# Causal attention, projection, layer norms and gated feed-forward on eight cores

A Trainium2 kernel in raw Bass for eight cores, and a series of changes to it. Each change is traced through the code, then its result is given.

`Prog` collects one instruction list per engine. Each list entry carries tickets, pairs of a semaphore and a count, and `emit` turns them into `wait_ge` calls on that engine's queue; every vector and scalar op adds 1 to `ve` or `se`, and every DMA adds 16 to its named semaphore. Chunks of `x` pass through the two buffers `xch[0]` and `xch[1]` while the tensor engine forms keys, values and queries, and `stage` with `fold` sums four weight groups through the `stg` buffers. Row tiles 3 to 0 and then 7 to 4 go through `scores`, `softmax`, `values`, `project` and a layer norm, after which the gate, up and down matmuls and a second norm write `outd`. SBUF buffers share fixed offsets and eight PSUM banks are reused by hand: `bf[bk]` holds the ticket of the last reader of a bank, and the first matmul or transpose of a reuse waits on it.

## The inputs

The reference program's inputs, by name, type and shape, before any split over the cores:

~~~text
L0_attn_x: float32 [2, 4096, 2048]
L0_attn_WQ: float32 [2048, 2048]
L0_attn_bQ: float32 [2048]
L0_attn_WK: float32 [512, 2048]
L0_attn_bK: float32 [512]
L0_attn_WV: float32 [512, 2048]
L0_attn_bV: float32 [512]
L0_attn_proj: float32 [2048, 2048]
L0_ffn_gate_w: float32 [5632, 2048]
L0_ffn_up_w: float32 [5632, 2048]
L0_ffn_down_w: float32 [2048, 5632]
L0_ffn_gate_s: float32 [5632]
L0_ffn_up_s: float32 [5632]
L0_ffn_down_s: float32 [2048]
~~~

## The kernel

This version passes the check below.

~~~python
import math
import numpy as np
import ml_dtypes
import concourse.bass as bass
import concourse.mybir as mybir
from concourse.bass_utils import run_bass_kernel_spmd
F32 = mybir.dt.float32
BF16 = mybir.dt.bfloat16
AF = mybir.ActivationFunctionType
OP = mybir.AluOpType
AX = mybir.AxisListType
D = 2048
CT = 16
DQ = 512
T = 4096
NQ = 1024
NT = 8
IT = 44
HI = 6
EPS = 1e-5
RSQ = math.sqrt(128.0)
NEG = -1.0e30
BASE = 16512
KB = 1024
class Prog:
    def __init__(self, nc):
        self.nc = nc
        self.sems = {}
        self.cnt = {}
        self.q = {"sync": [], "gpsimd": [], "scalar": [], "tensor": [], "vector": []}
        self.own = {"tensor": "pe", "vector": "ve", "scalar": "se", "gpsimd": "ge"}
    def sem(self, name):
        if name not in self.sems:
            self.sems[name] = self.nc.alloc_semaphore(name)
            self.cnt[name] = 0
        return name
    def op(self, eng, fn, waits=(), inc=True):
        name = self.sem(self.own[eng]) if inc else None
        self.q[eng].append((fn, [w for w in waits if w is not None], name, 1))
        if not inc:
            return None
        self.cnt[name] += 1
        return (name, self.cnt[name])
    def pe(self, fn, waits=(), inc=False):
        return self.op("tensor", fn, waits, inc)
    def ve(self, fn, waits=(), inc=True):
        return self.op("vector", fn, waits, inc)
    def se(self, fn, waits=(), inc=True):
        return self.op("scalar", fn, waits, inc)
    def dma(self, eng, fn, sem, waits=()):
        name = self.sem(sem)
        self.q[eng].append((fn, [w for w in waits if w is not None], name, 16))
        self.cnt[name] += 16
        return (name, self.cnt[name])
    def wait(self, eng, waits):
        self.q[eng].append((None, [w for w in waits if w is not None], None, 0))
    def emit(self):
        with self.nc.Block() as blk:
            for eng, items in self.q.items():
                def body(e, items=items):
                    seen = {}
                    for fn, waits, name, k in items:
                        for s, v in waits:
                            if seen.get(s, 0) < v:
                                e.wait_ge(self.sems[s], v)
                                seen[s] = v
                        if fn is not None:
                            ins = fn(e)
                            if name is not None:
                                ins.then_inc(self.sems[name], k)
                start = {"sync": blk.sync, "gpsimd": blk.gpsimd, "scalar": blk.scalar,
                                 "tensor": blk.tensor, "vector": blk.vector}[eng]
                start(body)
def build_program():
    nc = bass.Bass("TRN2", target_bir_lowering=False)
    def din(name, shape, dt=F32):
        return nc.dram_tensor(name, shape, dt, kind="ExternalInput").ap()
    xT = din("xT", [NT, 128, CT, 512])
    xq = din("xq", [NT, 128, D])
    wkd = din("wkd", [128, CT, DQ])
    wknd = din("wknd", [128, 4, D])
    wvd = din("wvd", [128, CT, DQ])
    wqd = din("wqd", [CT, 128, 4, DQ])
    prd = din("prd", [4, 4, 128, 4, 512])
    gud = din("gud", [IT, 128, 2, CT, 128])
    dnd = din("dnd", [4, 11, 128, 4, 512])
    bkd = din("bkd", [128, 4])
    bqd = din("bqd", [128, 4, 4])
    bqr = din("bqr", [4, DQ])
    bvr = din("bvr", [1, DQ])
    gsd = din("gsd", [128, IT])
    usd = din("usd", [128, IT])
    dsd = din("dsd", [1, D])
    mskd = din("mskd", [128, 512], BF16)
    idbd = din("idbd", [128, 128], BF16)
    outd = nc.dram_tensor("outd", [NQ, D], F32, kind="ExternalOutput").ap()
    x1fd = nc.dram_tensor("x1fd", [NQ, D], F32, kind="Internal").ap()
    out_r = outd.rearrange("(q p) o -> q p o", p=128)
    x1f_r = x1fd.rearrange("(q p) o -> q p o", p=128)
    x1f_c = x1fd.rearrange("(q p) o -> p q o", p=128)
    def sb(name, shape, dt, kb):
        return nc.alloc_sbuf_tensor_at(name, [128] + shape, dt, offset=BASE + int(kb * KB))
    kT = [sb("kT%d" % j, [4, 512], BF16, 80 + 8 * j) for j in range(HI)]
    vv = [sb("vv%d" % j, [4, 512], BF16, kb) for j, kb in enumerate((84, 92, 100, 108, 116, 124, 16, 20))]
    wkn = sb("wkn", [4, D], BF16, 0)
    qw = sb("qw", [CT, 256], BF16, 24)
    wk = sb("wk", [CT, DQ], BF16, 0)
    wv = sb("wv", [CT, DQ], BF16, 64)
    wqs = sb("wqs", [CT, DQ], BF16, 152)
    xown = sb("xown", [CT, 512], BF16, 16)
    xown4 = [sb("xown4", [CT, 128], BF16, 192), sb("xown5", [CT, 128], BF16, 196)]
    xch = [sb("xch0", [CT, 512], BF16, 32), sb("xch1", [CT, 512], BF16, 48)]
    stg = [sb("stg%d" % i, [4, 512], F32, 168 + 8 * i) for i in range(3)]
    pjs = sb("pjs", [4, D], BF16, 128)
    qT = sb("qT", [4, NQ], BF16, 144)
    qn = sb("qn", [DQ], BF16, 205)
    LSC = sb("lsc", [4, 512], F32, 24)
    LPP = [sb("lpp0", [4, 512], BF16, 184), sb("lpp1", [3, 512], BF16, 188)]
    LZN = sb("lzn", [512], BF16, 191)
    USC = sb("usc_", [8, 512], F32, 152)
    UPP = sb("upp", [8, 512], BF16, 184)
    UZN = sb("uzn", [512], BF16, 78)
    x1b = sb("x1b", [D], BF16, 74)
    y1 = [sb("y1%d" % i, [D], F32, kb) for i, kb in enumerate((168, 176, 152, 160))]
    pt = [sb("pt%d" % i, [4, 128], BF16, 192 + i) for i in range(4)]
    zT = [sb("zT%d" % i, [4, 128], BF16, 196 + i) for i in range(4)]
    x1T = [sb("x1T0", [CT, 512], BF16, 0), sb("x1T1", [CT, 512], BF16, 16)]
    gu = [sb("gu%d" % i, [2, CT, 128], BF16, 32 + 8 * i) for i in range(4)]
    hT = [sb("hT0", [IT, 512], BF16, 64), sb("hT1", [IT, 512], BF16, 108)]
    dT = [sb("dT%d" % i, [4, 512], BF16, 152 + 4 * i) for i in range(8)]
    sil = [sb("sil%d" % i, [512], F32, 200 + 2 * i) for i in range(2)]
    y2 = sb("y2", [NT, D], F32, 0)
    x1r = sb("x1r", [NT, 512], F32, 184)
    dsb = [sb("dsb0", [512], F32, 200), sb("dsb1", [512], F32, 202)]
    bvb = sb("bvb", [DQ], F32, 200)
    bqb = sb("bqb", [DQ], F32, 202)
    msk = sb("msk", [512], BF16, 204)
    o = 206.0
    def small(name, shape, dt=F32, size=4):
        nonlocal o
        t = sb(name, shape, dt, o)
        o += -(-math.prod(shape) * size // 32) * 32 / KB
        return t
    gsc = small("gsc", [IT])
    usc = small("usc", [IT])
    bkc = small("bkc", [4])
    bkh = small("bkh", [4, 2], BF16, 2)
    qb = small("qb", [2])
    bqc = small("bqc", [4])
    bq16 = small("bq16", [4, 4])
    idb = small("idb", [128], BF16, 2)
    mx = small("mx", [2, 8])
    nmx = small("nmx", [NT])
    sm = small("sm", [NT, 2])
    rec = small("rec", [NT])
    st = small("st", [2, 4, 6])
    mv = small("mv", [2, 2])
    ve_ = small("vpe", [2])
    lnv = small("lnv", [2])
    rstd = small("rstd", [2])
    st2 = sb("st2", [NT, 4, 6], F32, 204)
    mv2 = sb("mv2", [NT, 2], F32, 205)
    lv2 = sb("lv2", [NT, 3], F32, 205.25)
    assert o <= 207.8
    bank = [nc.alloc_psum_tensor("pb%d" % i, [128, 512], F32) for i in range(8)]
    bankb = [b[:].bitcast(BF16) for b in bank]
    P = Prog(nc)
    bf = [None] * 8
    t_wk, t_wv = [None] * CT, [None] * CT
    t_x = [[None] * CT for _ in range(NT)]
    def load_piece(dst, src, lo, hi, sem, table, waits=()):
        tk = P.dma("gpsimd", lambda e: e.dma_start(out=dst[:, lo:hi, :], in_=src[:, lo:hi, :]),
                   sem, waits)
        for ct in range(lo, hi):
            table[ct] = tk
    def load_x(j, waits):
        for p in range(4):
            load_piece(xch[j % 2], xT[j], 4 * p, 4 * p + 4, "x%d_%d" % (j % 2, p), t_x[j],
                       waits if p == 0 else ())
    cuts0 = [0, 1, 2, 4, 6, 8, 10, 12, 14, 16]
    for p, (lo, hi) in enumerate(zip(cuts0, cuts0[1:])):
        load_piece(wk, wkd, lo, hi, "wk%d" % p, t_wk)
        load_piece(xch[0], xT[0], lo, hi, "xa%d" % p, t_x[0])
        load_piece(wv, wvd, lo, hi, "wv%d" % p, t_wv)
    load_x(1, [t_x[0][12]])
    t_c = {}
    def const(nm, dst, src, waits=()):
        t_c[nm] = P.dma("sync", lambda e: e.dma_start(out=dst, in_=src), "c_" + nm, waits)
    const("bkc", bkc[:], bkd)
    const("bq16", bq16[:], bqd, [t_x[0][4]])
    for nm, dst, src in (("idb", idb[:], idbd), ("msk", msk[:], mskd), ("gsc", gsc[:], gsd),
                         ("usc", usc[:], usd), ("bvb", bvb[:], bvr.broadcast_to([128, DQ]))):
        const(nm, dst, src)
    const("bqr", stg[0][:], bqr.unsqueeze(0).broadcast_to([128, 4, DQ]), [t_x[1][15]])
    t_bqc = P.ve(lambda e: e.tensor_reduce(bqc[:], bq16[:], axis=AX.X, op=OP.add), [t_c["bq16"]])
    t_stg = [None, None, None]
    t_wq, t_pj = [None] * CT, [None] * 16
    fold_q = []
    def stage(src, table, i, dst, b, gate=None):
        tl = P.dma("sync", lambda e: e.dma_start(out=stg[b][:], in_=src), "stg%d" % b,
                   [t_stg[b], gate])
        fold_q.append((b, tl, table, i, dst))
    def fold():
        b, tl, table, i, dst = fold_q.pop(0)
        t1 = P.ve(lambda e: e.tensor_add(stg[b][:, 0:2, :], stg[b][:, 0:2, :], stg[b][:, 2:4, :]),
                  [tl])
        t_stg[b] = table[i] = P.ve(
            lambda e: e.tensor_add(dst, stg[b][:, 0, :], stg[b][:, 1, :]), [t1])
        return b
    n_wq = n_pj = 0
    def stage_wq(b, gate=None):
        nonlocal n_wq
        i = n_wq
        n_wq += 1
        stage(wqd[i], t_wq, i, wqs[:, i, :], b, gate)
    def stage_pj(b):
        nonlocal n_pj
        i = n_pj
        n_pj += 1
        g, c = i % 4, i // 4
        stage(prd[g, c], t_pj, i, pjs[:, g, c * 512:(c + 1) * 512], b)
    def folds_wq(n):
        for _ in range(n):
            b = fold()
            if n_wq < CT:
                stage_wq(b)
            else:
                stage_pj(b)
    def folds_pj(n):
        for _ in range(n):
            b = fold()
            if n_pj < 16 and not (b == 2 and n_pj >= 6):
                stage_pj(b)
    t_kT = [[None] * 4 for _ in range(NT)]
    t_vv = [None] * 32
    t_own = [None] * 6
    t_qT = [None] * NT
    t_kv = [None] * NT
    def evac_k(j, dq, bk, tm):
        t_kT[j][dq] = bf[bk] = P.se(lambda e: e.activation(
            out=kT[j][:, dq, :], in_=bank[bk][:], func=AF.Identity,
            bias=bkc[:, dq:dq + 1]), [tm, t_c["bkc"]])
    def evac_v(j, sv, bk, tm):
        t_vv[j * 4 + sv] = bf[bk] = P.ve(lambda e: e.tensor_add(
            vv[j][:, sv, :], bank[bk][:], bvb[:]), [tm, t_c["bvb"]])
    def mm_k(j, dq, ct, bk, waits, inc):
        return P.pe(lambda e: e.matmul(
            bank[bk][:], wk[:, ct, dq * 128:(dq + 1) * 128], xch[j % 2][:, ct, :],
            start=(ct == 0), stop=(ct == CT - 1)), waits, inc)
    def mm_v(j, sv, ct, bk, waits, inc):
        return P.pe(lambda e: e.matmul(
            bank[bk][:], xch[j % 2][:, ct, sv * 128:(sv + 1) * 128], wv[:, ct, :],
            start=(ct == 0), stop=(ct == CT - 1)), waits, inc)
    def k_group(j, dq, bk):
        for ct in range(CT):
            tm = mm_k(j, dq, ct, bk, [t_x[j][ct], bf[bk] if ct == 0 else None], ct == CT - 1)
        evac_k(j, dq, bk, tm)
    def v_group(j, sv, bk):
        for ct in range(CT):
            tm = mm_v(j, sv, ct, bk, [t_wv[ct], t_x[j][ct], bf[bk] if ct == 0 else None], ct == CT - 1)
        evac_v(j, sv, bk, tm)
        t_kv[j] = tm
    def k_outer(j):
        for ct in range(CT):
            for dq in range(4):
                tm = mm_k(j, dq, ct, dq, [t_x[j][ct], bf[dq] if ct == 0 else None], ct == CT - 1)
                if ct == CT - 1:
                    evac_k(j, dq, dq, tm)
    def own_copy(j):
        dst = xown[:, :, j * 128:(j + 1) * 128] if j < 4 else xown4[j - 4][:]
        t_own[j] = P.ve(lambda e: e.tensor_copy(dst, xch[j % 2][:, :, 0:128]),
                        [t_x[j][ct] for ct in range(CT)])
    def kv_first():
        for ct in range(CT):
            last = ct == CT - 1
            for dq in range(4):
                tm = mm_k(0, dq, ct, dq, [t_wk[ct], t_x[0][ct]], last)
                if last:
                    evac_k(0, dq, dq, tm)
            for sv in range(4):
                tm = mm_v(0, sv, ct, 4 + sv, [t_wv[ct]], last)
                if last:
                    evac_v(0, sv, 4 + sv, tm)
        t_kv[0] = tm
        own_copy(0)
    def q_batch():
        for ct in range(CT):
            for dq in range(4):
                tm = P.pe(lambda e, ct=ct, dq=dq: e.matmul(
                    bank[dq][:], wqs[:, ct, dq * 128:(dq + 1) * 128], xown[:, ct, :],
                    start=(ct == 0), stop=(ct == CT - 1)),
                    [t_wq[ct], t_own[3], bf[dq]] if ct == 0 else [t_wq[ct]], ct == CT - 1)
                if ct == CT - 1:
                    t_qT[0] = bf[dq] = P.se(lambda e, dq=dq: e.activation(
                        out=qT[:, dq, 0:512], in_=bank[dq][:], func=AF.Identity,
                        bias=bqc[:, dq:dq + 1]), [tm, t_bqc])
        for i in range(1, 4):
            t_qT[i] = t_qT[0]
    t_qn = [None] * NT
    t_qn_free = None
    t_bqb = None
    def q_tile(i, bk):
        src = xown4[i - 4][:] if i < 6 else xch[i % 2][:, :, 0:128]
        for ct in range(CT):
            tm = P.pe(lambda e, ct=ct: e.matmul(
                bank[bk][:], src[:, ct, :], wqs[:, ct, :],
                start=(ct == 0), stop=(ct == CT - 1)),
                [bf[bk], t_wq[CT - 1], t_own[5]] if ct == 0 else (), ct == CT - 1)
        if i > 5:
            t_kv[i] = tm
        t_qn[i] = bf[bk] = P.ve(lambda e: e.tensor_add(qn[:], bank[bk][:], bqb[:]),
                                [tm, t_bqb, t_qn_free])
    def q_turn(i, bk):
        nonlocal t_qn_free
        for dq in range(4):
            tm = P.pe(lambda e, dq=dq: e.transpose(
                bankb[bk][:, dq * 128:(dq + 1) * 128], qn[:, dq * 128:(dq + 1) * 128],
                idb[:]), [bf[bk], t_qn[i], t_c["idb"]] if dq == 0 else (), dq == 3)
        t_qn_free = tm
        t_qT[i] = bf[bk] = P.se(lambda e: e.activation(
            out=qT[:, :, i * 128:(i + 1) * 128],
            in_=bankb[bk][:, 0:512].rearrange("p (d t) -> p d t", d=4), func=AF.Copy), [tm])
    kv_first()
    stage_wq(1, t_x[1][15])
    stage_wq(2)
    t_wkn = None
    for j in range(1, HI):
        load_x(j + 1, [t_kv[j - 1], t_own[j - 1]])
        if j == 1:
            k_outer(j)
        else:
            for dq in range(4):
                k_group(j, dq, dq)
        tk = t_kT[j][3]
        for sv in range(4):
            v_group(j, sv, 4 + sv)
        own_copy(j)
        if j == 1:
            t = P.ve(lambda e: e.tensor_add(stg[0][:, 0:2, :], stg[0][:, 0:2, :], stg[0][:, 2:4, :]),
                     [t_c["bqr"]])
            t_bqb = t_stg[0] = P.ve(
                lambda e: e.tensor_add(bqb[:], stg[0][:, 0, :], stg[0][:, 1, :]), [t])
            stage_wq(0)
        if j < 5:
            folds_wq([0, 3, 4, 4, 5][j])
        if j == 5:
            load_x(7, [t_kv[5], t_own[5]])
            t_wkn = [P.dma("gpsimd", lambda e, h=h: e.dma_start(
                out=wkn[:, 2 * h:2 * h + 2, :], in_=wknd[:, 2 * h:2 * h + 2, :]), "wkn%d" % h, [tk])
                for h in range(2)]
            folds_pj(3)
            q_batch()
            q_tile(5, 5)
            folds_pj(3)
    order = [3, 2, 1, 0, 7, 6, 5, 4]
    place = {i: m for m, i in enumerate(order)}
    S_BANKS, T_BANKS, Z_BANK = [2, 3], [4, 5, 7], 6
    ns = nt = npt = 0
    t_sc = {}
    t_pp = {}
    t_zn_free = None
    t_pt = [None] * 4
    t_zT = [None] * 4
    t_zTr = [None] * NT
    t_exp = [None] * NT
    t_nm = [None] * NT
    t_last_sc = [None] * NT
    t_qw = t_qb = None
    t_qw2 = []
    def query_keys():
        nonlocal t_qw, t_qb
        t1 = P.ve(lambda e: e.tensor_copy(bkh[:, :, 0], bkc[:]), [t_c["bkc"]])
        t_bkh = P.ve(lambda e: e.tensor_sub(bkh[:, :, 1], bkc[:], bkh[:, :, 0]), [t1])
        for h in range(8):
            bk = h % 2
            for d in (2 * h, 2 * h + 1):
                for g in range(4):
                    tm = P.pe(lambda e, d=d, g=g, bk=bk: e.matmul(
                        bank[bk][:, (d % 2) * 256:(d % 2 + 1) * 256],
                        wkn[:, g, d * 128:(d + 1) * 128], qT[:, g, HI * 128:NQ],
                        start=(g == 0), stop=(g == 3)),
                        [bf[bk], *t_wkn, t_qT[6], t_qT[7]] if d % 2 == 0 and g == 0 else (),
                        d % 2 == 1 and g == 3)
            dst = qw[:, 2 * h:2 * h + 2, :].rearrange("p d t -> p (d t)")
            if h % 2 == 0:
                t_a = bf[bk] = P.se(lambda e, dst=dst, bk=bk: e.activation(
                    out=dst, in_=bank[bk][:], func=AF.Copy), [tm, t_sc["l"]])
            else:
                t_b = bf[bk] = P.ve(lambda e, dst=dst, bk=bk: e.tensor_copy(dst, bank[bk][:]),
                                    [tm, t_sc["l"]])
        for i in (6, 7):
            for g in range(4):
                tm = P.pe(lambda e, i=i, g=g: e.matmul(
                    bank[7][:, 2 * (i - HI):2 * (i - HI) + 2], qT[:, g, i * 128:(i + 1) * 128],
                    bkh[:, g, :], start=(g == 0), stop=(g == 3)),
                    [bf[7], t_bkh] if i == 6 and g == 0 else (), i == 7 and g == 3)
        t_qb = bf[7] = P.ve(lambda e: e.tensor_reduce(
            qb[:], bank[7][:, 0:4].rearrange("p (i h) -> p i h", i=2), axis=AX.X, op=OP.add), [tm])
        t_qw = t_a
        t_qw2.append(t_b)
    t_z = [None] * NT
    t_zn = [None] * NT
    t_x1b = [None] * NT
    t_xb_free = None
    t_st1 = [None] * NT
    t_xq = [None] * NT
    t_x1T = [None] * NT
    t_stat = [None] * NT
    t_rec = [None] * NT
    t_norm = [None] * NT
    t_n = [None] * NT
    def sc_of(i):
        return (USC, "u") if i > 3 else (LSC, "l")
    def pp_of(i):
        return (UPP, "u") if i > 3 else (LPP[(3 - i) % 2], (3 - i) % 2)
    buf1 = [0, 1, 0, 1, 0, 1, 2, 3]
    def load_xq(m):
        i, b = order[m], buf1[m]
        w = [t_st1[order[m - 2]], t_x1b[order[m - 2]]] if 2 <= m < 6 else ([t_stg[b]] if m < 2 else [t_exp[4][-1]])
        t_xq[i] = P.dma("sync", lambda e: e.dma_start(out=y1[b][:], in_=xq[i]), "xq%d" % b,
                        [t for t in w if t is not None])
    def scores(i):
        nonlocal ns
        b = place[i] % 2
        buf, key = sc_of(i)
        for c in range(i, -1, -1):
            bk = S_BANKS[ns % 2]
            ns += 1
            if c < HI:
                for dq in range(4):
                    tm = P.pe(lambda e, c=c, dq=dq, bk=bk: e.matmul(
                        bank[bk][:], qT[:, dq, i * 128:(i + 1) * 128], kT[c][:, dq, :],
                        start=(dq == 0), stop=(dq == 3 and c < i)),
                        [bf[bk], t_qT[i], t_kT[c][3]] if dq == 0 else (), dq == 3 and c < i)
            else:
                for ct in range(CT):
                    tm = P.pe(lambda e, c=c, ct=ct, bk=bk: e.matmul(
                        bank[bk][:], qw[:, ct, (i - HI) * 128:(i - HI + 1) * 128], xch[c % 2][:, ct, :],
                        start=(ct == 0), stop=(ct == CT - 1 and c < i)),
                        [bf[bk], t_qw, *t_qw2, t_x[c][15]] if ct == 0 else (), ct == CT - 1 and c < i)
            if c == i:
                tm = P.pe(lambda e, bk=bk: e.matmul(
                    bank[bk][:], idb[:], msk[:], start=False, stop=True), [t_c["msk"], t_c["idb"]], True)
            tv = bf[bk] = P.ve(lambda e, c=c, bk=bk: e.tensor_scalar(
                out=buf[:, i - c, :], in0=bank[bk][:],
                scalar1=qb[:, i - HI:i - HI + 1] if c >= HI else 0.0, scalar2=None,
                op0=OP.add, op1=OP.max, accum_out=mx[:, b, c:c + 1]),
                [tm, t_sc.get(key), t_qb if c >= HI else None])
        tn = P.ve(lambda e: e.tensor_reduce(
            nmx[:, i:i + 1], mx[:, b, 0:i + 1], axis=AX.X, op=OP.max, negate=True), [tv])
        t_nm[i] = tn
        t_last_sc[i] = tm
    def softmax(i):
        buf, key = sc_of(i)
        pb, pkey = pp_of(i)
        tn = t_nm[i]
        n = i + 1
        cuts = [(0, (n + 1) // 2, 0), ((n + 1) // 2, n, 1)] if n > 2 else [(0, n, 0)]
        te = []
        for lo, hi, h in cuts:
            te.append(P.se(lambda e, lo=lo, hi=hi, h=h: e.activation(
                out=pb[:, lo:hi, :], in_=buf[:, lo:hi, :], func=AF.Exp,
                bias=nmx[:, i:i + 1], scale=1.0, accum_out=sm[:, i, h:h + 1]), [tn, t_pp.get(pkey)]))
        t_sc[key] = te[-1]
        t_exp[i] = [te[0] if p < cuts[0][1] else te[-1] for p in range(n)]
    def turn_p(i, c):
        nonlocal nt, npt
        pb, pkey = pp_of(i)
        bk = T_BANKS[nt % 3]
        nt += 1
        r = npt % 4
        npt += 1
        for j in range(4):
            tm = P.pe(lambda e, j=j: e.transpose(
                bankb[bk][:, j * 128:(j + 1) * 128], pb[:, i - c, j * 128:(j + 1) * 128], idb[:]),
                [bf[bk], t_exp[i][i - c]] if j == 0 else (), j == 3)
        t_pp[pkey] = tm
        tv = bf[bk] = P.se(lambda e: e.activation(
            out=pt[r][:].rearrange("p j t -> p (j t)"), in_=bankb[bk][:, 0:512], func=AF.Copy),
            [tm, t_pt[r]])
        return r, tv
    def values(i, hooks=None):
        hooks = hooks or {}
        cs = list(range(i, -1, -1))
        ready = {}
        for m in range(len(cs) + 2):
            if m < len(cs):
                ready[m] = turn_p(i, cs[m])
            if m >= 2:
                c = cs[m - 2]
                r, tv = ready[m - 2]
                for j in range(4):
                    first, last = m == 2 and j == 0, m == len(cs) + 1 and j == 3
                    tm = P.pe(lambda e, c=c, r=r, j=j, first=first, last=last: e.matmul(
                        bank[Z_BANK][:], pt[r][:, j, :], vv[c][:, j, :],
                        start=first, stop=last),
                        [tv, t_vv[c * 4 + 3], bf[Z_BANK] if first else None] if j == 0 else (), j == 3)
                t_pt[r] = tm
            if m in hooks:
                hooks[m]()
        t_z[i] = tm
        zn = UZN if i > 3 else LZN
        t_zn[i] = bf[Z_BANK] = P.ve(lambda e: e.tensor_copy(zn[:], bank[Z_BANK][:]),
                                    [tm, t_zn_free])
    def turn_z(i):
        nonlocal nt, t_zn_free
        zn = UZN if i > 3 else LZN
        bk = T_BANKS[nt % 3]
        nt += 1
        for d in range(4):
            tm = P.pe(lambda e, d=d: e.transpose(
                bankb[bk][:, d * 128:(d + 1) * 128], zn[:, d * 128:(d + 1) * 128], idb[:]),
                [bf[bk], t_zn[i]] if d == 0 else (), d == 3)
        t_zn_free = tm
        t_zTr[i] = bf[bk] = P.ve(lambda e: e.tensor_copy(
            zT[i % 4][:].rearrange("p d t -> p (d t)"), bankb[bk][:, 0:512]), [tm, t_zT[i % 4]])
    def reciprocal(i):
        if i > 1:
            t1 = P.ve(lambda e: e.tensor_scalar(
                out=rec[:, i:i + 1], in0=sm[:, i, 0:1], scalar1=sm[:, i, 1:2], scalar2=RSQ,
                op0=OP.add, op1=OP.mult), [t_exp[i][-1]])
        else:
            t1 = P.ve(lambda e: e.tensor_scalar(
                out=rec[:, i:i + 1], in0=sm[:, i, 0:1], scalar1=RSQ, scalar2=None,
                op0=OP.mult), [t_exp[i][-1]])
        t_rec[i] = P.ve(lambda e: e.reciprocal(rec[:, i:i + 1], rec[:, i:i + 1]), [t1])
    def project(i, c, pb):
        b, h = buf1[place[i]], place[i] % 2
        if c == 0:
            reciprocal(i)
        for d in range(4):
            tm = P.pe(lambda e, d=d: e.matmul(
                bank[pb][:], zT[i % 4][:, d, :], pjs[:, d, c * 512:(c + 1) * 512],
                start=(d == 0), stop=(d == 3)),
                [bf[pb], t_zTr[i], t_pj[4 * c + 3]] if d == 0 else (), d == 3)
        ty = bf[pb] = P.ve(lambda e: e.scalar_tensor_tensor(
            out=y1[b][:, c * 512:(c + 1) * 512], in0=bank[pb][:], scalar=rec[:, i:i + 1],
            in1=y1[b][:, c * 512:(c + 1) * 512], op0=OP.mult, op1=OP.add),
            [tm, t_rec[i], t_xq[i]])
        ts = P.ve(lambda e: e.bn_stats(out=st[:, h, c, :], in_=y1[b][:, c * 512:(c + 1) * 512]),
                  [ty])
        t_zT[i % 4] = tm
        if c == 3:
            t1 = P.ve(lambda e: e.bn_aggr(out=mv[:, h, :], in_=st[:, h].rearrange("p a s -> p (a s)")),
                      [ts])
            t_stat[i] = P.ve(lambda e: e.tensor_scalar(
                out=ve_[:, h:h + 1], in0=mv[:, h, 1:2], scalar1=float(EPS), scalar2=None, op0=OP.add),
                [t1])
    def norm_a(i):
        b, h = buf1[place[i]], place[i] % 2
        t1 = P.se(lambda e: e.activation(out=lnv[:, h:h + 1], in_=ve_[:, h:h + 1], func=AF.Ln), [t_stat[i]])
        t1 = P.se(lambda e: e.activation(out=rstd[:, h:h + 1], in_=lnv[:, h:h + 1], func=AF.Exp,
                                         scale=-0.5), [t1])
        t_n[i] = P.ve(lambda e: e.tensor_scalar(
            out=y1[b][:], in0=y1[b][:], scalar1=mv[:, h, 0:1], scalar2=rstd[:, h:h + 1],
            op0=OP.subtract, op1=OP.mult), [t1])
        t_st1[i] = P.dma("sync", lambda e: e.dma_start(out=x1f_r[i], in_=y1[b][:]), "x1f%d" % b, [t_n[i]])
    def norm_b(i):
        m, b = place[i], buf1[place[i]]
        t_x1b[i] = P.se(lambda e: e.activation(out=x1b[:], in_=y1[b][:], func=AF.Copy),
                        [t_n[i], t_xb_free])
        if m + 2 < 6:
            load_xq(m + 2)
    def turn_x1(i):
        nonlocal nt, t_xb_free
        for h in range(2):
            bk = T_BANKS[nt % 3]
            nt += 1
            for d in range(8):
                tm = P.pe(lambda e, d=d, h=h, bk=bk: e.transpose(
                    bankb[bk][:, d * 128:(d + 1) * 128],
                    x1b[:, (h * 8 + d) * 128:(h * 8 + d + 1) * 128], idb[:]),
                    [bf[bk], t_x1b[i]] if d == 0 else (), d == 7)
            src = bankb[bk].rearrange("p (d t) -> p d t", d=8)
            dst = x1T[i // 4][:, h * 8:h * 8 + 8, (i % 4) * 128:(i % 4 + 1) * 128]
            if h == 0:
                ta = bf[bk] = P.se(lambda e, dst=dst, src=src: e.activation(
                    out=dst, in_=src, func=AF.Copy), [tm])
            else:
                tb = bf[bk] = P.ve(lambda e, dst=dst, src=src: e.tensor_copy(dst, src), [tm])
        t_xb_free = tm
        t_x1T[i] = [ta, tb]
    t_gu = [[None, None] for _ in range(IT)]
    t_gu_free = [None] * 4
    gu_at = {}
    ngu = 0
    t_sil = [None] * 2
    t_h = [[None, None] for _ in range(IT)]
    nu = 0
    def load_gu(it, waits=()):
        nonlocal ngu
        s = ngu % 4
        ngu += 1
        gu_at[it] = (s, P.dma("gpsimd", lambda e: e.dma_start(out=gu[s][:], in_=gud[it]),
                              "gu%d" % s, list(waits) + [t_gu_free[s]]))
    def half(it, tch, w, bk, more=()):
        s, tg = gu_at[it]
        xw = [t for i in range(4 * tch, 4 * tch + 4) for t in t_x1T[i]]
        for ct in range(CT):
            tm = P.pe(lambda e, ct=ct: e.matmul(
                bank[bk][:], gu[s][:, w, ct, :], x1T[tch][:, ct, :],
                start=(ct == 0), stop=(ct == CT - 1)),
                [tg, bf[bk]] + xw if ct == 0 else (), ct == CT - 1)
        t_gu_free[s] = tm
        return tm
    def unit(it, tch, gb, ub, more=(), between=()):
        nonlocal nu
        s = nu % 2
        nu += 1
        tm = half(it, tch, 0, gb)
        ta = bf[gb] = P.se(lambda e: e.activation(
            out=sil[s][:], in_=bank[gb][:], func=AF.Silu, scale=gsc[:, it:it + 1]),
            [tm, t_sil[s], t_c["gsc"], *more])
        for fn in between:
            fn()
        tm = half(it, tch, 1, ub)
        t_h[it][tch] = bf[ub] = t_sil[s] = P.ve(lambda e: e.scalar_tensor_tensor(
            out=hT[tch][:, it, :], in0=bank[ub][:], scalar=usc[:, it:it + 1],
            in1=sil[s][:], op0=OP.mult, op1=OP.mult), [tm, ta, t_c["usc"], *more])
    v_group(6, 0, 0)
    q_turn(5, 5)
    scores(3)
    softmax(3)
    q_tile(4, 1)
    folds_pj(1)
    v_group(6, 1, 0)
    values(3)
    scores(2)
    softmax(2)
    q_turn(4, 5)
    folds_pj(1)
    v_group(6, 2, 1)
    turn_z(3)
    v_group(6, 3, 0)
    folds_pj(1)
    values(2)
    scores(1)
    softmax(1)
    q_tile(6, 1)
    folds_pj(1)
    turn_z(2)
    v_group(7, 0, 0)
    folds_pj(1)
    q_turn(6, 5)
    values(1)
    q_tile(7, 1)
    folds_pj(1)
    scores(0)
    softmax(0)
    turn_z(1)
    v_group(7, 1, 0)
    folds_pj(1)
    q_turn(7, 5)
    v_group(7, 2, 1)
    folds_pj(1)
    values(0)
    v_group(7, 3, 0)
    folds_pj(2)
    load_xq(0)
    load_xq(1)
    turn_z(0)
    query_keys()
    FIRST = 6
    u_more = [t_vv[31], t_qn[7]]
    def part(i, c, pb):
        return lambda: project(i, c, pb)
    prev = None
    for i, lo in ((7, 3), (6, 2), (5, 1), (4, 0)):
        scores(i)
        if i == 6:
            for it in range(4):
                load_gu(it, [t_last_sc[6]] if it == 0 else ())
        if prev is not None:
            turn_x1(lo + 1)
        softmax(i)
        if prev is not None:
            turn_z(prev)
        project(lo, 0, 0)
        project(lo, 1, 1)
        values(i, {1: part(lo, 2, 0), 2: part(lo, 3, 1), i - 1: lambda lo=lo: norm_a(lo),
                   i + 1: lambda lo=lo: norm_b(lo)})
        prev = i
    load_xq(6)
    load_xq(7)
    project(7, 0, 0)
    project(7, 1, 1)
    turn_x1(0)
    project(7, 2, 7)
    project(7, 3, 6)
    turn_z(4)
    unit(0, 0, 0, 1, u_more, [lambda: norm_a(7)])
    norm_b(7)
    load_gu(4)
    project(6, 0, 7)
    project(6, 1, 6)
    unit(1, 0, 0, 1, u_more, [part(6, 2, 7), part(6, 3, 6), lambda: turn_x1(7), lambda: norm_a(6)])
    norm_b(6)
    load_gu(5)
    project(5, 0, 7)
    project(5, 1, 6)
    unit(2, 0, 0, 1, u_more, [part(5, 2, 7), part(5, 3, 6), lambda: turn_x1(6), lambda: norm_a(5)])
    norm_b(5)
    project(4, 0, 7)
    project(4, 1, 6)
    unit(3, 0, 0, 1, u_more, [part(4, 2, 7), part(4, 3, 6), lambda: turn_x1(5), lambda: norm_a(4)])
    norm_b(4)
    unit(4, 0, 0, 1, u_more)
    turn_x1(4)
    unit(5, 0, 0, 1, u_more)
    att_end = [w for i in range(NT) for w in t_x1T[i]] + [t_st1[i] for i in (7, 6, 5, 4)]
    ring = [0, 1, 2, 3, 4, 5, 6, 7]
    nr = 0
    seq = [(2, 1), (3, 1), (4, 1), (5, 1)]
    again = [0, 1]
    for it in range(FIRST, IT):
        seq += [(it, 1), (it, 0)]
        if it in (12, 20):
            seq.append(((it - 12) // 8, 1))
    loads = [s[0] for n, s in enumerate(seq) if n >= 4 and s[1] == 1]
    t_dT = [None] * 44
    t_dT_free = [None] * 44
    def load_dT(s, waits):
        t_dT[s] = P.dma("gpsimd", lambda e: e.dma_start(out=dT[s % 8][:], in_=dnd[s // 11, s % 11]),
                        "dT%d" % (s % 8), waits)
    left = {}
    for it, h in seq:
        left[it] = left.get(it, 0) + 1
    for n, (it, h) in enumerate(seq):
        unit(it, h, ring[nr % 8], ring[(nr + 1) % 8], att_end if n == 0 else ())
        nr += 2
        left[it] -= 1
        if left[it] == 0 and loads:
            load_gu(loads.pop(0))
        if (it, h) == (16, 0):
            for s in range(8):
                load_dT(s, att_end)
    t_ds = [None] * 4
    t_add = [None] * NT
    t_x1r = None
    t_out = []
    gate_end = [t_h[IT - 1][0], t_h[IT - 1][1]]
    def down(ch):
        nonlocal t_x1r
        t_ds[ch] = P.dma("sync", lambda e, ch=ch: e.dma_start(
            out=dsb[ch % 2][:], in_=dsd[:, ch * 512:(ch + 1) * 512].broadcast_to([128, 512])),
            "ds%d" % (ch % 2), [t_add[NT - 1]] if ch >= 2 else gate_end)
        t_x1r = P.dma("sync", lambda e, ch=ch: e.dma_start(
            out=x1r[:], in_=x1f_c[:, :, ch * 512:(ch + 1) * 512]), "x1r",
            [t_st1[i] for i in range(NT)] + (gate_end if ch == 0 else [t_add[NT - 1]]))
        def mm(tt, it, waits, inc):
            s = ch * 11 + it // 4
            return P.pe(lambda e: e.matmul(
                bank[tt][:], hT[tt // 4][:, it, (tt % 4) * 128:(tt % 4 + 1) * 128], dT[s % 8][:, it % 4, :],
                start=(it == 0), stop=(it == IT - 1)), waits, inc)
        cut = 40 if ch < 3 else 12
        tm = None
        for it in range(cut):
            s = ch * 11 + it // 4
            for tt in range(NT):
                hw = t_h[IT - 5] if it == 0 else (t_h[IT - 1] if it == IT - 4 else [])
                tm = mm(tt, it, [t_dT[s], bf[tt] if it == 0 else None, *hw], it % 4 == 3 and tt == NT - 1)
            if it % 4 == 3:
                t_dT_free[s] = tm
                if s + 8 < 44:
                    load_dT(s + 8, [tm])
        t_st = [None] * NT
        for tt in range(NT):
            for it in range(cut, IT):
                s = ch * 11 + it // 4
                hw = t_h[IT - 1] if it == IT - 4 else []
                tm = mm(tt, it, [t_dT[s], *hw] if it % 4 == 0 else (), it == IT - 1)
            t_st[tt] = bf[tt] = P.ve(lambda e, tt=tt: e.scalar_tensor_tensor(
                out=y2[:, tt, ch * 512:(ch + 1) * 512], in0=bank[tt][:], scalar=1.0,
                in1=dsb[ch % 2][:], op0=OP.mult, op1=OP.mult), [tm, t_ds[ch], *(gate_end if ch == 0 else ())])
            if ch == 3:
                ta = P.ve(lambda e, tt=tt: e.tensor_add(
                    y2[:, tt, ch * 512:(ch + 1) * 512], y2[:, tt, ch * 512:(ch + 1) * 512],
                    x1r[:, tt, :]), [t_st[tt], t_x1r])
                tb = P.ve(lambda e, tt=tt: e.bn_stats(
                    out=st2[:, tt, ch, :], in_=y2[:, tt, ch * 512:(ch + 1) * 512]), [ta])
                t1 = P.ve(lambda e, tt=tt: e.bn_aggr(
                    out=mv2[:, tt, :], in_=st2[:, tt].rearrange("p a s -> p (a s)")), [tb])
                t1 = P.ve(lambda e, tt=tt: e.tensor_scalar(
                    out=lv2[:, tt, 0:1], in0=mv2[:, tt, 1:2], scalar1=float(EPS), scalar2=None,
                    op0=OP.add), [t1])
                t1 = P.se(lambda e, tt=tt: e.activation(
                    out=lv2[:, tt, 1:2], in_=lv2[:, tt, 0:1], func=AF.Ln), [t1])
                t1 = P.se(lambda e, tt=tt: e.activation(
                    out=lv2[:, tt, 2:3], in_=lv2[:, tt, 1:2], func=AF.Exp, scale=-0.5), [t1])
                npart = 4 if tt == NT - 1 else 1
                w = D // npart
                for q in range(npart):
                    tn = P.ve(lambda e, tt=tt, q=q, w=w: e.tensor_scalar(
                        out=y2[:, tt, q * w:(q + 1) * w], in0=y2[:, tt, q * w:(q + 1) * w],
                        scalar1=mv2[:, tt, 0:1], scalar2=lv2[:, tt, 2:3],
                        op0=OP.subtract, op1=OP.mult), [t1])
                    t_out.append(P.dma("sync", lambda e, tt=tt, q=q, w=w: e.dma_start(
                        out=out_r[tt][:, q * w:(q + 1) * w], in_=y2[:, tt, q * w:(q + 1) * w]),
                        "out", [tn]))
        s0 = ch * 11 + cut // 4
        for s in range(s0, ch * 11 + 11):
            t_dT_free[s] = tm
            if s + 8 < 44:
                load_dT(s + 8, [tm])
        if ch < 3:
            for tt in range(NT):
                t_add[tt] = P.ve(lambda e, tt=tt: e.tensor_add(
                    y2[:, tt, ch * 512:(ch + 1) * 512], y2[:, tt, ch * 512:(ch + 1) * 512],
                    x1r[:, tt, :]), [t_st[tt], t_x1r])
                P.ve(lambda e, tt=tt: e.bn_stats(
                    out=st2[:, tt, ch, :], in_=y2[:, tt, ch * 512:(ch + 1) * 512]), [t_add[tt]])
    for ch in range(4):
        down(ch)
    P.wait("sync", [t_out[-1]])
    P.emit()
    return nc
def rows(c):
    b, cc = c // 4, c % 4
    return b, (np.arange(NT)[:, None] * 512 + cc * 128 + np.arange(128)[None, :]).reshape(-1)
def kernel(L0_attn_x, L0_attn_WQ, L0_attn_bQ, L0_attn_WK, L0_attn_bK,
           L0_attn_WV, L0_attn_bV, L0_attn_proj, L0_ffn_gate_w, L0_ffn_up_w,
           L0_ffn_down_w, L0_ffn_gate_s, L0_ffn_up_s, L0_ffn_down_s):
    f32 = np.float32
    def arr(a):
        return np.asarray(a, f32)
    def con(a):
        return np.ascontiguousarray(a)
    x = arr(L0_attn_x)
    WQ, WK, WV, proj = arr(L0_attn_WQ), arr(L0_attn_WK), arr(L0_attn_WV), arr(L0_attn_proj)
    wkd = con(WK.reshape(DQ, CT, 128).transpose(2, 1, 0))
    wvd = con(WV.reshape(DQ, CT, 128).transpose(2, 1, 0))
    wknd = con(WK.reshape(4, 128, D).transpose(1, 0, 2))
    wqd = con(WQ.reshape(4, DQ, CT, 128).transpose(2, 3, 0, 1))
    prd = con(proj.reshape(4, 4, 128, 4, 512).transpose(1, 3, 2, 0, 4))
    g4 = arr(L0_ffn_gate_w).reshape(IT, 128, CT, 128).transpose(0, 3, 2, 1)
    u4 = arr(L0_ffn_up_w).reshape(IT, 128, CT, 128).transpose(0, 3, 2, 1)
    gud = con(np.stack([g4, u4], axis=2))
    dnd = con(arr(L0_ffn_down_w).reshape(4, 512, 11, 4, 128).transpose(0, 2, 4, 3, 1))
    bQ = arr(L0_attn_bQ)
    shared = dict(
        wkd=wkd, wknd=wknd, wvd=wvd, wqd=wqd, prd=prd, gud=gud, dnd=dnd,
        bkd=con(arr(L0_attn_bK).reshape(4, 128).T),
        bqd=con(bQ.reshape(4, 4, 128).transpose(2, 1, 0)),
        bqr=con(bQ.reshape(4, DQ)),
        bvr=con(arr(L0_attn_bV).reshape(1, DQ)),
        gsd=con(arr(L0_ffn_gate_s).reshape(IT, 128).T),
        usd=con(arr(L0_ffn_up_s).reshape(IT, 128).T),
        dsd=con(arr(L0_ffn_down_s).reshape(1, D)),
        idbd=np.eye(128, dtype=f32).astype(ml_dtypes.bfloat16))
    in_maps = []
    for c in range(8):
        b, own = rows(c)
        cc = c % 4
        tiles = [cc] + [t for t in range(4) if t != cc]
        xb = x[b].reshape(NT, 4, 128, D)[:, tiles].reshape(NT, 512, CT, 128)
        xTc = con(xb.transpose(0, 3, 2, 1))
        s = np.concatenate([t * 128 + np.arange(128) for t in tiles])
        t = cc * 128 + np.arange(128)
        m = np.where(s[None, :] > t[:, None], f32(NEG), f32(0.0)).astype(ml_dtypes.bfloat16)
        in_maps.append(dict(shared, xT=xTc, xq=con(x[b][own].reshape(NT, 128, D)), mskd=con(m)))
    nc = build_program()
    res = run_bass_kernel_spmd(nc, in_maps, core_ids=list(range(8)))
    outp = np.empty((2, T, D), dtype=f32)
    for c in range(8):
        b, own = rows(c)
        outp[b, own] = np.asarray(res.results[c]["outd"], dtype=f32)
    return outp
~~~

## The check

Each version is built for the chip and then run in the instruction-level simulator with its race detector on. The run must end, and the outputs must be finite and agree with the reference within bounds. A version can fail by a data race (a PSUM bank conflict among them), a semaphore race, a deadlock, NaN or inf, wrong values, a read of memory that it has not written, or a refusal by the build. The simulator fills memory that was never written with NaN and refuses most reads of bytes that still belong to an earlier tile.

## Change 1, to the kernel above

~~~diff
--- before.py
+++ after.py
@@ -177,12 +177,12 @@
         for p in range(4):
             load_piece(xch[j % 2], xT[j], 4 * p, 4 * p + 4, "x%d_%d" % (j % 2, p), t_x[j],
                        waits if p == 0 else ())
-    cuts0 = [0, 1, 2, 4, 6, 8, 10, 12, 14, 16]
+    cuts0 = [0, 2, 4, 8, 12, 14, 16]
     for p, (lo, hi) in enumerate(zip(cuts0, cuts0[1:])):
         load_piece(wk, wkd, lo, hi, "wk%d" % p, t_wk)
         load_piece(xch[0], xT[0], lo, hi, "xa%d" % p, t_x[0])
         load_piece(wv, wvd, lo, hi, "wv%d" % p, t_wv)
-    load_x(1, [t_x[0][12]])
+    load_x(1, [t_wk[14]])
     t_c = {}
     def const(nm, dst, src, waits=()):
         t_c[nm] = P.dma("sync", lambda e: e.dma_start(out=dst, in_=src), "c_" + nm, waits)
~~~

This change splits the initial `wk`, `xch[0]` and `wv` loads into six pieces instead of nine, and makes `load_x(1, ...)` wait on `t_wk[14]` instead of `t_x[0][12]`. Two things are to be checked: whether every `ct` read in `kv_first` lies in a piece whose ticket the tensor queue has waited on, and whether `xch[1]` is free to be written once `t_wk[14]` is reached.

`cuts0` holds the edges 0, 2, 4, 8, 12, 14 and 16, so the `zip` yields six ranges that meet end to end over the 16 values of `ct`. Each `load_piece` call of this loop has its own semaphore, `wk0` to `wk5`, `xa0` to `xa5` and `wv0` to `wv5`. The loop `for ct in range(lo, hi):` gives each `ct` the ticket of the piece that holds it, count 16. In `kv_first`, `mm_k` waits on `[t_wk[ct], t_x[0][ct]]`. `mm_v` reads the same `ct` of `xch[0]` later on the same queue and adds `[t_wv[ct]]`. Every read stands behind the full 16 of its pieces.

`xch[1]` occupies KB 48 to 64. The loads issued before it fill `wk` at 0 to 16, `xch[0]` at 32 to 48 and `wv` at 64 to 80, and `load_x(1, ...)` is the first access to its own range. `t_wk[14]` is the piece 14 to 16, `wk5` at 16, a DMA without waits issued earlier on the gpsimd queue. The wait is therefore met and only sets the pace. Readers of chunk 1 carry `t_x[1][ct]` themselves.

Verdict: it passes the check.

Result: the version passed the check.

## Change 2, on top of change 1

~~~diff
--- before.py
+++ after.py
@@ -187,12 +187,12 @@
     def const(nm, dst, src, waits=()):
         t_c[nm] = P.dma("sync", lambda e: e.dma_start(out=dst, in_=src), "c_" + nm, waits)
     const("bkc", bkc[:], bkd)
-    const("bq16", bq16[:], bqd, [t_x[0][4]])
-    for nm, dst, src in (("idb", idb[:], idbd), ("msk", msk[:], mskd), ("gsc", gsc[:], gsd),
-                         ("usc", usc[:], usd), ("bvb", bvb[:], bvr.broadcast_to([128, DQ]))):
+    const("bvb", bvb[:], bvr.broadcast_to([128, DQ]), [t_x[0][4]])
+    const("bqr", stg[0][:], bqr.unsqueeze(0).broadcast_to([128, 4, DQ]), [t_x[1][15]])
+    for nm, dst, src in (("bq16", bq16[:], bqd), ("idb", idb[:], idbd), ("msk", msk[:], mskd),
+                         ("gsc", gsc[:], gsd), ("usc", usc[:], usd)):
         const(nm, dst, src)
-    const("bqr", stg[0][:], bqr.unsqueeze(0).broadcast_to([128, 4, DQ]), [t_x[1][15]])
-    t_bqc = P.ve(lambda e: e.tensor_reduce(bqc[:], bq16[:], axis=AX.X, op=OP.add), [t_c["bq16"]])
+    t_bqc = None
     t_stg = [None, None, None]
     t_wq, t_pj = [None] * CT, [None] * 16
     fold_q = []
@@ -229,7 +229,7 @@
     def folds_pj(n):
         for _ in range(n):
             b = fold()
-            if n_pj < 16 and not (b == 2 and n_pj >= 6):
+            if n_pj < 16 and b < 2:
                 stage_pj(b)
     t_kT = [[None] * 4 for _ in range(NT)]
     t_vv = [None] * 32
@@ -261,25 +261,27 @@
         evac_v(j, sv, bk, tm)
         t_kv[j] = tm
     def k_outer(j):
-        for ct in range(CT):
+        for lo in range(0, CT, 4):
             for dq in range(4):
-                tm = mm_k(j, dq, ct, dq, [t_x[j][ct], bf[dq] if ct == 0 else None], ct == CT - 1)
-                if ct == CT - 1:
+                for ct in range(lo, lo + 4):
+                    tm = mm_k(j, dq, ct, dq, [t_x[j][ct], bf[dq] if ct == 0 else None], ct == CT - 1)
+                if lo + 4 == CT:
                     evac_k(j, dq, dq, tm)
     def own_copy(j):
         dst = xown[:, :, j * 128:(j + 1) * 128] if j < 4 else xown4[j - 4][:]
         t_own[j] = P.ve(lambda e: e.tensor_copy(dst, xch[j % 2][:, :, 0:128]),
                         [t_x[j][ct] for ct in range(CT)])
     def kv_first():
-        for ct in range(CT):
-            last = ct == CT - 1
+        for lo, hi in zip(cuts0, cuts0[1:]):
             for dq in range(4):
-                tm = mm_k(0, dq, ct, dq, [t_wk[ct], t_x[0][ct]], last)
-                if last:
+                for ct in range(lo, hi):
+                    tm = mm_k(0, dq, ct, dq, [t_wk[ct], t_x[0][ct]], ct == CT - 1)
+                if hi == CT:
                     evac_k(0, dq, dq, tm)
             for sv in range(4):
-                tm = mm_v(0, sv, ct, 4 + sv, [t_wv[ct]], last)
-                if last:
+                for ct in range(lo, hi):
+                    tm = mm_v(0, sv, ct, 4 + sv, [t_wv[ct]], ct == CT - 1)
+                if hi == CT:
                     evac_v(0, sv, 4 + sv, tm)
         t_kv[0] = tm
         own_copy(0)
@@ -325,7 +327,8 @@
     stage_wq(2)
     t_wkn = None
     for j in range(1, HI):
-        load_x(j + 1, [t_kv[j - 1], t_own[j - 1]])
+        if j < 5:
+            load_x(j + 1, [t_kv[j - 1], t_own[j - 1]])
         if j == 1:
             k_outer(j)
         else:
@@ -338,20 +341,21 @@
         if j == 1:
             t = P.ve(lambda e: e.tensor_add(stg[0][:, 0:2, :], stg[0][:, 0:2, :], stg[0][:, 2:4, :]),
                      [t_c["bqr"]])
+            t_bqc = P.ve(lambda e: e.tensor_reduce(bqc[:], bq16[:], axis=AX.X, op=OP.add),
+                         [t_c["bq16"]])
             t_bqb = t_stg[0] = P.ve(
                 lambda e: e.tensor_add(bqb[:], stg[0][:, 0, :], stg[0][:, 1, :]), [t])
             stage_wq(0)
         if j < 5:
             folds_wq([0, 3, 4, 4, 5][j])
         if j == 5:
+            load_x(6, [t_kv[4], t_own[4], t_wq[14]])
             load_x(7, [t_kv[5], t_own[5]])
             t_wkn = [P.dma("gpsimd", lambda e, h=h: e.dma_start(
                 out=wkn[:, 2 * h:2 * h + 2, :], in_=wknd[:, 2 * h:2 * h + 2, :]), "wkn%d" % h, [tk])
                 for h in range(2)]
-            folds_pj(3)
             q_batch()
             q_tile(5, 5)
-            folds_pj(3)
     order = [3, 2, 1, 0, 7, 6, 5, 4]
     place = {i: m for m, i in enumerate(order)}
     S_BANKS, T_BANKS, Z_BANK = [2, 3], [4, 5, 7], 6
@@ -505,7 +509,7 @@
     def turn_z(i):
         nonlocal nt, t_zn_free
         zn = UZN if i > 3 else LZN
-        bk = T_BANKS[nt % 3]
+        bk = T_BANKS[nt % len(T_BANKS)]
         nt += 1
         for d in range(4):
             tm = P.pe(lambda e, d=d: e.transpose(
@@ -564,7 +568,7 @@
     def turn_x1(i):
         nonlocal nt, t_xb_free
         for h in range(2):
-            bk = T_BANKS[nt % 3]
+            bk = T_BANKS[nt % len(T_BANKS)]
             nt += 1
             for d in range(8):
                 tm = P.pe(lambda e, d=d, h=h, bk=bk: e.transpose(
@@ -619,23 +623,28 @@
             in1=sil[s][:], op0=OP.mult, op1=OP.mult), [tm, ta, t_c["usc"], *more])
     v_group(6, 0, 0)
     q_turn(5, 5)
+    folds_pj(1)
     scores(3)
     softmax(3)
+    folds_pj(1)
     q_tile(4, 1)
     folds_pj(1)
     v_group(6, 1, 0)
+    folds_pj(1)
     values(3)
     scores(2)
     softmax(2)
+    folds_pj(1)
     q_turn(4, 5)
-    folds_pj(1)
     v_group(6, 2, 1)
+    folds_pj(1)
     turn_z(3)
     v_group(6, 3, 0)
     folds_pj(1)
     values(2)
     scores(1)
     softmax(1)
+    folds_pj(1)
     q_tile(6, 1)
     folds_pj(1)
     turn_z(2)
@@ -647,6 +656,7 @@
     folds_pj(1)
     scores(0)
     softmax(0)
+    folds_pj(1)
     turn_z(1)
     v_group(7, 1, 0)
     folds_pj(1)
@@ -655,11 +665,11 @@
     folds_pj(1)
     values(0)
     v_group(7, 3, 0)
+    turn_z(0)
+    query_keys()
     folds_pj(2)
     load_xq(0)
     load_xq(1)
-    turn_z(0)
-    query_keys()
     FIRST = 6
     u_more = [t_vv[31], t_qn[7]]
     def part(i, c, pb):
@@ -677,11 +687,13 @@
             turn_z(prev)
         project(lo, 0, 0)
         project(lo, 1, 1)
-        values(i, {1: part(lo, 2, 0), 2: part(lo, 3, 1), i - 1: lambda lo=lo: norm_a(lo),
+        project(lo, 2, 0)
+        values(i, {1: part(lo, 3, 1), i - 1: lambda lo=lo: norm_a(lo),
                    i + 1: lambda lo=lo: norm_b(lo)})
         prev = i
     load_xq(6)
     load_xq(7)
+    T_BANKS.remove(7)
     project(7, 0, 0)
     project(7, 1, 1)
     turn_x1(0)
@@ -752,7 +764,7 @@
             return P.pe(lambda e: e.matmul(
                 bank[tt][:], hT[tt // 4][:, it, (tt % 4) * 128:(tt % 4 + 1) * 128], dT[s % 8][:, it % 4, :],
                 start=(it == 0), stop=(it == IT - 1)), waits, inc)
-        cut = 40 if ch < 3 else 12
+        cut = 40 if ch < 3 else 16
         tm = None
         for it in range(cut):
             s = ch * 11 + it // 4
~~~

This change reorders constant loads, matmul loops, `load_x(6)`, `folds_pj` calls and projections, stops restaging `stg[2]` for `pjs`, shrinks `T_BANKS` late, and raises the last `cut` to 16. Two things are to be checked: whether the last fold from `stg[2]` is ordered before `softmax(3)` writes `LPP[0]`, and whether no `turn_p` call, which indexes `T_BANKS` by `nt % 3`, follows `T_BANKS.remove(7)`.

The 16 `folds_wq` steps rotate through buffers 1, 2, 0, and the last three restage with `stage_pj` on 2, 0 and 1. The head of `fold_q` is thus on `stg[2]`, the sixth load there, `stg2` at 96, and `b < 2` admits no seventh. `stg[2]` spans KB 184 to 192, `LPP[0]` 184 to 188. The `folds_pj(1)` before `scores(3)` pops that piece: its first add waits for 96, its second reads the sum. `softmax(3)` waits on `t_nm[3]`, a later vector op whose `ve` count includes both adds. VectorE is strict FIFO (the Trainium skill, "PSUM — Partial Sum Buffer"), so the adds are finished first.

Only `values` calls `turn_p`, and its last call is `values(4)` inside the loop. `T_BANKS.remove(7)` runs after that loop during the build, so `nt % 3` always indexes three entries. Later `turn_z` and `turn_x1` use `len(T_BANKS)` and wait on `bf[bk]`.

Fourteen `folds_pj(1)` and one `folds_pj(2)` still fold all 16 pieces, `t_bqc` is set before `q_batch`, and `load_x(6)` keeps `t_kv[4]` and `t_own[4]`.

Verdict: it passes the check.

Result: the version passed the check.

## Change 3, on top of change 2

~~~diff
--- before.py
+++ after.py
@@ -375,8 +375,16 @@
         nonlocal t_qw, t_qb
         t1 = P.ve(lambda e: e.tensor_copy(bkh[:, :, 0], bkc[:]), [t_c["bkc"]])
         t_bkh = P.ve(lambda e: e.tensor_sub(bkh[:, :, 1], bkc[:], bkh[:, :, 0]), [t1])
+        for i in (6, 7):
+            for g in range(4):
+                tm = P.pe(lambda e, i=i, g=g: e.matmul(
+                    bank[6][:, 2 * (i - HI):2 * (i - HI) + 2], qT[:, g, i * 128:(i + 1) * 128],
+                    bkh[:, g, :], start=(g == 0), stop=(g == 3)),
+                    [bf[6], t_bkh, t_qT[6], t_qT[7]] if i == 6 and g == 0 else (), i == 7 and g == 3)
+        t_qb = bf[6] = P.ve(lambda e: e.tensor_reduce(
+            qb[:], bank[6][:, 0:4].rearrange("p (i h) -> p i h", i=2), axis=AX.X, op=OP.add), [tm])
         for h in range(8):
-            bk = h % 2
+            bk = (0, 1, 7)[h % 3]
             for d in (2 * h, 2 * h + 1):
                 for g in range(4):
                     tm = P.pe(lambda e, d=d, g=g, bk=bk: e.matmul(
@@ -392,14 +400,6 @@
             else:
                 t_b = bf[bk] = P.ve(lambda e, dst=dst, bk=bk: e.tensor_copy(dst, bank[bk][:]),
                                     [tm, t_sc["l"]])
-        for i in (6, 7):
-            for g in range(4):
-                tm = P.pe(lambda e, i=i, g=g: e.matmul(
-                    bank[7][:, 2 * (i - HI):2 * (i - HI) + 2], qT[:, g, i * 128:(i + 1) * 128],
-                    bkh[:, g, :], start=(g == 0), stop=(g == 3)),
-                    [bf[7], t_bkh] if i == 6 and g == 0 else (), i == 7 and g == 3)
-        t_qb = bf[7] = P.ve(lambda e: e.tensor_reduce(
-            qb[:], bank[7][:, 0:4].rearrange("p (i h) -> p i h", i=2), axis=AX.X, op=OP.add), [tm])
         t_qw = t_a
         t_qw2.append(t_b)
     t_z = [None] * NT
@@ -470,7 +470,7 @@
     def turn_p(i, c):
         nonlocal nt, npt
         pb, pkey = pp_of(i)
-        bk = T_BANKS[nt % 3]
+        bk = T_BANKS[nt % len(T_BANKS)]
         nt += 1
         r = npt % 4
         npt += 1
~~~

This change computes `qb` in bank 6 at the start of `query_keys`, rotates the `qw` products over banks 0, 1 and 7, and makes `turn_p` index by `len(T_BANKS)`. Two things are to be checked: whether the moved `qb` matmuls wait for `qT`, `bkh` and the last reader of bank 6, and whether `t_qw` and `t_qw2` still cover every `qw` evacuation under the three-bank rotation.

The first `qb` matmul carries `[bf[6], t_bkh, t_qT[6], t_qT[7]]`. `bf[6]` is the ticket of the `tensor_copy` that ends `values(0)`, the last reader of `Z_BANK`, and `t_bkh` follows `t1`, so both columns of `bkh` exist. Tiles 6 and 7 accumulate one after the other in columns 0:2 and 2:4. The second `start` clears written-bits of the bank and not its data (the Trainium skill, "PSUM — Partial Sum Buffer"), so the finished sums of tile 6 stay. The reduction waits on the last matmul, and `values(7)` waits on `bf[6]`, now `t_qb`.

For `h` 0 to 7 the banks are 0, 1, 7, 0, 1, 7, 0, 1, and the first matmul of each `h` waits on `bf[bk]`, which each evacuation renews. The evacuating engine follows `h % 2`, not the bank: scalar takes 0, 2, 4, 6 and vector 1, 3, 5, 7. `t_a` ends at 6 and `t_b` at 7, and each count includes that engine's three earlier copies. `scores` waits on `t_qw` and `*t_qw2`, so all of `qw` is covered. At every `turn_p`, `T_BANKS` has three entries, so its index is unchanged.

Verdict: it passes the check.

Result: the version passed the check.

## Change 4, to the kernel above

~~~diff
--- before.py
+++ after.py
@@ -257,7 +257,7 @@
         evac_k(j, dq, bk, tm)
     def v_group(j, sv, bk):
         for ct in range(CT):
-            tm = mm_v(j, sv, ct, bk, [t_wv[ct], t_x[j][ct], bf[bk] if ct == 0 else None], ct == CT - 1)
+            tm = mm_v(j, sv, ct, bk, [t_wv[ct], bf[bk] if ct == 0 else None], ct == CT - 1)
         evac_v(j, sv, bk, tm)
         t_kv[j] = tm
     def k_outer(j):
~~~

This change removes the `t_x[j][ct]` wait from the matmuls issued by `v_group`, leaving the waits on `t_wv[ct]` and `bf[bk]`. Two things are to be checked: whether for `j` from 1 to 5 the tensor queue has already waited on every piece of `xch[j % 2]` in `k_outer` or `k_group`, and whether for `j` of 6 and 7 an earlier tensor-queue wait covers the `load_x` pieces.

For `j` from 1 to 5 the loop runs `k_outer(j)` or four `k_group` calls before `v_group`. Their `mm_k` matmuls carry `t_x[j][ct]` for all 16 values of `ct`, hence all four pieces. `v_group` follows on the same tensor queue, so its reads of `xch[j % 2]` stand behind those waits.

Chunks 6 and 7 have no key group. The first reader of chunk 6 is `v_group(6, 0, 0)`. Piece 0 of the even chunks counts on `x0_0`: chunk 2 brings it to 16, chunk 4 to 32, chunk 6 to 48, while chunk 0 used `xa0` to `xa8`. The tensor queue has waited for 32, in `k_group(4, ...)`. The remaining waits are `t_wv[0]`, met in `kv_first`, and `bf[0]`, the `q_batch` activation, which depends on its matmul and `t_bqc`. None of these depends on `load_x(6, ...)`.

The first matmul into bank 0 therefore reads `xch[0]` unordered against the DMA that fills it, a data race. `q_tile(6, 1)`, with no `t_x` wait, and `v_group(7, 0, 0)` have the same gap but stand later in the queue.

Verdict: it fails with a data race.

Result: the version failed with a data race.

~~~text
RaceCondition: Single-core race (core 0)
READ(xch0_65) without proper synchronization with prior op WRITE(xch0_65) that updates x0_0 to 48, but this READ only waited on x0_0 >= 32. The prior op is SDMA packets on SWDGE queue 0 (qPoolDynamic) engines 0,1,2,3,4,5,6,7,8,9,10,11,12,13,14,15 (#47 on engine 0).
Prior Instruction I-346 :  PL DMACopy out=[dt.bfloat16@xch0_65_set:[[8192, 128], [1, 2048]]] in=[dt.float32@xT_set+6291456:[[8192, 128], [1, 2048]]] queue=qPoolDynamic mode=Copy oob_is_err=True cce_op=AluOpType.bypass single_packet=False ant_dge_precooked=False  update:S[x0_0]+=16
[cut]
~~~

## Change 5, on top of change 2

~~~diff
--- before.py
+++ after.py
@@ -375,8 +375,16 @@
         nonlocal t_qw, t_qb
         t1 = P.ve(lambda e: e.tensor_copy(bkh[:, :, 0], bkc[:]), [t_c["bkc"]])
         t_bkh = P.ve(lambda e: e.tensor_sub(bkh[:, :, 1], bkc[:], bkh[:, :, 0]), [t1])
+        for i in (6, 7):
+            for g in range(4):
+                tm = P.pe(lambda e, i=i, g=g: e.matmul(
+                    bank[6][:, 2 * (i - HI):2 * (i - HI) + 2], qT[:, g, i * 128:(i + 1) * 128],
+                    bkh[:, g, :], start=(g == 0), stop=(g == 3)),
+                    [bf[6], t_bkh, t_qT[6], t_qT[7]] if i == 6 and g == 0 else (), i == 7 and g == 3)
+        t_qb = bf[6] = P.ve(lambda e: e.tensor_reduce(
+            qb[:], bank[6][:, 0:4].rearrange("p (i h) -> p i h", i=2), axis=AX.X, op=OP.add), [tm])
         for h in range(8):
-            bk = h % 2
+            bk = (0, 1, 7)[h % 3]
             for d in (2 * h, 2 * h + 1):
                 for g in range(4):
                     tm = P.pe(lambda e, d=d, g=g, bk=bk: e.matmul(
~~~

This change adds a `qb` computation in bank 6 at the start of `query_keys`, keeps the existing one in bank 7 at its end, and rotates the `qw` products over banks 0, 1 and 7. Two things are to be checked: whether the two writes of `qb` are ordered and `scores` waits on the later, and whether each reuse of bank 7 waits on the `bf[7]` of its previous reader.

Both reductions write `qb` on the vector queue. The later one waits on the bank 7 `qb` matmuls, and the first of those waits on `bf[7]`, at that moment the ticket of the `h` = 5 `tensor_copy`. That copy is a vector op queued after the first reduction, and VectorE is strict FIFO (the Trainium skill, "PSUM — Partial Sum Buffer"), so its `ve` count includes the first reduction. The order is first reduction, copy, matmuls, second reduction. Both sum the same products of `qT` and `bkh`. `t_qb` is assigned last from the second, and `scores`, called afterwards, takes that ticket for `c >= HI`.

Bank 7 was last used by `turn_z(1)`, where `nt` is 11, and `h` = 2 waits on its copy through `bf[bk]`. `h` = 5 waits on the scalar evacuation of `h` = 2, and the `qb` group on the vector copy of `h` = 5. The next user is the first `turn_p` of `values(7)`, `nt` 14, which waits on `bf[7]`, now `t_qb`. Bank 6 is taken after `bf[6]` of `values(0)`, and `values(7)` waits on the first reduction.

Verdict: it passes the check.

Result: the version passed the check.
